# A change to a kernel

A Trainium2 kernel in raw Bass. Each change is traced through the code before it is run; then its result is given, and at the end why.

## The inputs

From the reference program:

~~~python
kernel_name = 'mk_flamingo_gated_d1_seqx_r8_16f9f3'
~~~

The reference program's inputs, by name, type and shape:

~~~text
x: float32 [8, 128, 512]
ctx_4096: float32 [8, 128, 512]
mask_BxSxS2_bk0: bool [8, 128, 128]
g_xattn: float32 [1]
g_ffn: float32 [1]
L0_xattn_position_bias: float32 [32, 128, 128]
L0_xattn_ln_weight: float32 [512]
L0_xattn_w_q: float32 [4096, 512]
L0_xattn_w_k: float32 [4096, 512]
L0_xattn_w_v: float32 [4096, 512]
L0_xattn_w_out: float32 [512, 4096]
L0_ffn_weight: float32 [512, 512]
L0_ffn_weight_scale: float32 [1]
L0_ffn_bias: float32 [512]
~~~

## The kernel

This version passes the check below. Parts that the changes do not touch are left out, as marked.

~~~python
from contextlib import ExitStack
import concourse.bass as bass
from concourse import mybir
ALU = mybir.AluOpType
ACT = mybir.ActivationFunctionType
F32 = mybir.dt.float32
F32R = mybir.dt.float32r
BF16 = mybir.dt.bfloat16
U8 = mybir.dt.uint8
P = 128
BANKS = 8
EPS = 1e-5
# ... lines 13 to 16 left out
class Part:
    def __init__(self, steps, first_step, first_split):
# ... lines 19 to 21 left out
        self.index = {step: n for n, step in enumerate(steps)}
        self.splits = [sum(s[0] not in UNSPLIT for s in steps[:n + 1]) for n in range(len(steps))]
    def bank(self, step):
        return (self.first_step + self.index[step]) % BANKS
    def done(self, step, i=0):
        return self.first_step + self.index[step] + 1 + i * len(self.steps)
    def split(self, step, i=0):
        return self.first_split + self.splits[self.index[step]] + i * self.splits[-1]
    def fillable(self, step, *operands, i=0):
        n = max([self.index[step] - BANKS + 1] + [self.index[s] + 1 for s in operands])
        return max(self.first_step + n, 0) + i * len(self.steps)
def flamingo_layer(nc, x, ctx_rows, mask, g_xattn, g_ffn, pos_bias, ln_weight, w_q, w_k, w_v, w_out,
                   w_ffn, w_ffn_scale, ffn_bias, out):
    B, L, D = x.shape
    HD = w_q.shape[0]
    H = HD // P
    C = D // P
    PAIRS = H // 2
    LOOPS = PAIRS - 2
    HB = B // 2
    assert L == P and D == 4 * P and HB * P == 512
# ... lines 43 to 57 stand in the diff
        ("V", j) for j in range(B // 2)]
    PROJECTIONS = ([("Q", 0, 0), ("Q", 0, 1)] + quarters("A", 0) + quarters("S", 0)
                   + [("Q", 1, 0), ("Q", 1, 1)] + quarters("A", 1)
                   + quarters("S", 1) + [("V", j) for j in range(B // 2)])
    BODY = PROJECTIONS + [("O", b) for b in range(B)]
    TAIL = [("LO", b) for b in range(6)] + [("YT", 0), ("LO", 6), ("LO", 7)]
    for b in range(1, B):
        TAIL += [("YT", b), ("F", b - 1)]
    TAIL += [("F", B - 1)]
    EPILOGUE = (PROJECTIONS[:12] + [("TF", j) for j in range(C)] + PROJECTIONS[12:]
# ... lines 68 to 73 left out
    assert len(ENTRY) % BANKS == 0 and len(BODY) % BANKS == 0 and len(BODY_UNITS) % 2 == 0
# ... lines 75 to 84 left out
    with ExitStack() as stack:
        def sb(name, shape, dtype):
            return stack.enter_context(nc.sbuf_tensor(name, shape, dtype))
        def sem(name):
            return stack.enter_context(nc.semaphore(name))
        banks = [stack.enter_context(nc.psum_tensor(f"bank{k}", [P, 512], F32)) for k in range(BANKS)]
# ... lines 91 to 93 left out
        ctxT = halves("ctxT", [P, C, B * P])
        wqT = halves("wqT", [P, C, P])
        wvT = halves("wvT", [P, C, 2 * P])
        def layout(*tensors):
            with ExitStack() as scope:
                return [scope.enter_context(nc.sbuf_tensor(*tensor)) for tensor in tensors]
        ctx_area, t_rows, tT_whole, kw_whole, _, kw_sets, kw_sums, _, xT_f32, _, staged, gathered = layout(
            ("ctx_area", [P, B, D], F32), ("t_rows", [P, HB, 4, 2 * P], F32),
            ("tT", [P, 2, 4, 2, 512], F32R), ("kw", [P, 2, 7, 2, P], F32R), ("kw_pad", [P, 512], F32),
            ("kw_sets", [P, 2, 5, 2, P], F32), ("kw_sums", [P, 3, 2, P], F32), ("sum_pad2", [P, 256], F32),
            ("xT_f32", [P, 2, D], F32), ("kept_pad", [P, 1024], F32),
            ("staged", [P, 4, 512], F32), ("gathered", [P, 4, 512], F32))
        xT_whole, attnT_whole, v_whole, pT_whole, woT_whole, qT_whole, attn_sum, attn_part, kT, scores_area = layout(
            ("xT", [P, 2, C, B * P], F32R), ("attnT", [P, 2, 2, B * P], F32R), ("v", [P, 2, B, 2 * P], F32R),
# ... lines 108 to 114 left out
        xT, attnT, v, pT, woT, qT, tT, kw = [
# ... lines 116 to 128 left out
        weight_f32 = sb("weight_f32", [P, 2, C, P], F32)
# ... lines 130 to 155 left out
        std = sb("std", [P, B], F32)
        rstd = sb("rstd", [P, B], F32)
        sqrt_dummy = sb("sqrt_dummy", [P, 1], F32)
        hvar = sb("hvar", [P, B], F32)
        rms = sb("rms", [P, B], F32)
        rrms = sb("rrms", [P, B], F32)
        shift = sb("shift", [P, B], F32)
        neg_mean = sb("neg_mean", [P, B], F32)
        bank_full = sem("bank_full")
# ... lines 165 to 183 stand in the diff
        u4_made = sem("u4_made")
        key_blocks = ("C11", "C12", "C21", "C22")
        block_ready = {name: sem(f"ready_{name}") for name in key_blocks}
        block_stored = {name: sem(f"stored_{name}") for name in key_blocks}
        keys_landed = [sem(f"keys_landed{s}") for s in range(2)]
        k_hi_ready = sem("k_hi_ready")
        k_ready = sem("k_ready")
        bounds_set = sem("bounds_set")
        ctx_landed = [sem(f"ctx_landed{b}") for b in range(B)]
# ... lines 193 to 253 left out
        def target(part, step):
            kind, n = step[0], step[1]
            bank = banks[part.bank(step)][:, :]
            four = bank.rearrange("p (c n) -> p c n", c=C)
            if kind == "TF":
                return [t[:, :, n * P:(n + 1) * P] for t in wfT] + [four]
            if kind == "PT":
                return [t[:, n * HB:(n + 1) * HB, :] for t in pT] + [four]
            if kind == "V":
                return [t[:, 2 * n:2 * n + 2, :] for t in v] + [bank.rearrange("p (b n) -> p b n", b=2)]
            assert kind == "Q"
            half = step[2]
# ... lines 266 to 272 stand in the diff
            rows_at = slice(b * P, (b + 1) * P)
            if kind == "TT":
                return [t[:, 2 * turn[2]:2 * turn[2] + 2, :, rows_at].rearrange("p t c n -> p (t c) n")
                        for t in tT] + [bank]
            return [t[:, :, rows_at] for t in ctxT] + [bank]
        def x_target(b):
            return [xT_f32[:, b % 2, :].rearrange("p (c n) -> p c n", c=C)] + [
                t[:, :, b * P:(b + 1) * P] for t in xT]
        def key_weights(name, u):
            whole = ("A11", "A12", "A21", "A22", "S4")
            if name in whole:
                return kw_sets[:, u % 2, whole.index(name), :, :]
            return kw_sums[:, ("S3", "S2", "S1").index(name), :, :]
# ... lines 286 to 291 stand in the diff
                flat, at = kw_sums[:, 0:1, :, :], slice(4, 5)
            else:
# ... lines 294 to 300 stand in the diff
        def weight_unit(units, unit):
            kind, s, _ = unit
            flat = weight_f32[:, (units.first_step + units.index[unit]) % 2, :, :]
            if kind in ("TO", "TP"):
                return raw_o[:, s, :].rearrange("p (c n) -> p c n", n=P), flat, *[
                    t[:, s, :].rearrange("p (c n) -> p c n", n=P) for t in (woT if kind == "TO" else woT_of_last)]
            if kind == "TV":
                return raw_v[:, :, s * P:(s + 1) * P], flat, *[t[:, :, s * P:(s + 1) * P] for t in wvT]
            return raw_q[:, :, s * P:(s + 1) * P], flat, *wqT
        def y_target(b):
            return [t[:, :, b * P:(b + 1) * P] for t in ctxT] + [
                banks[tail.bank(("YT", b))][:, :].rearrange("p (c n) -> p c n", c=C)]
        def blocks(part, step):
            bank = banks[part.bank(step)][:, :].rearrange("p (b t n) -> p b t n", b=2, t=2)
# ... lines 315 to 319 left out
        def pT_halves(half):
            return [pT_f32[:, half, :].rearrange("p (b n) -> p b n", b=HB)] + [
                t[:, half * HB:(half + 1) * HB, :] for t in pT]
        block = stack.enter_context(nc.Block())
        @block.sync
        def _(sp):
# ... lines 326 to 328 left out
            def load_q(pair):
                load_blocks(raw_q.rearrange("p c (k a) -> p c k a", a=32), lambda g: wq_blocks[pair, g], wq_landed)
            def load_k(pair):
                load_blocks(raw_k.rearrange("p c (k a) -> p c k a", a=32), lambda g: wk_blocks[pair, g], wk_landed)
            def load_v(pair):
                load_blocks(raw_v.rearrange("p c (k a) -> p c k a", a=32), lambda g: wv_blocks[pair, g], wv_landed)
            def load_o(pair):
                for s in range(2):
                    load_blocks(raw_o[:, s, :].rearrange("p (k a) -> p k a", a=32),
                                lambda g: wo_blocks[pair, g, :, s], wo_landed)
            def load_ctx(b):
                sp.dma_start(ctx_tile[b], ctx_rows[b]).then_inc(ctx_landed[b], 16)
            def load_keys(pair, s):
                sp.dma_start(kept_area[:, s, 1, :], keys[2 * pair + s]).then_inc(keys_landed[s], 16)
# ... lines 343 to 347 left out
                if b >= 2:
                    sp.wait_ge(xT_split, b - 1)
                for j in range(4):
                    sp.dma_start(xT_f32[32 * j:32 * (j + 1), b % 2, :].rearrange("p (c i q) -> p c i q", i=4, q=32),
                                 blocked_x[b].rearrange("(i p) (c j q) -> j p c i q", p=32, j=4, q=32)[j]
                                 ).then_inc(xT_landed[b % 2], 16)
            def store_block(name, u):
                s, half = int(name[1]) - 1, int(name[2]) - 1
                sp.wait_ge(block_ready[name], u + 1)
# ... lines 357 to 367 stand in the diff
                sp.dma_start(acc[:, 2 * j:2 * j + 2, :],
                             x[2 * j:2 * j + 2].rearrange("b p d -> p b d")).then_inc(x_landed[j], 16)
            sp.wait_ge(kw_turned, 4)
            load_k(2)
            sp.dma_start(ln_row, ln_weight.partition_broadcast(P)).then_inc(ln_landed, 16)
            sp.dma_start(mask_u8[:, :, :], mask.rearrange("b q k -> q b k")).then_inc(mask_landed, 16)
            sp.dma_start(pos[:, :, :], pos_pairs[0]).then_inc(pos_landed, 16)
# ... lines 375 to 381 stand in the diff
                    store_x_blocks(u - 5)
                if u + 3 < UNITS:
                    sp.wait_ge(kw_turned, 2 * (u + 3))
                    load_k(u + 3)
                store_block("C21", u)
                if 6 <= u < 6 + B:
                    load_xT(u - 6)
                store_block("C12", u)
                if u == 3:
                    load_q(0)
                    load_v(0)
                if u == UNITS - 6:
                    for name in key_blocks:
                        sp.wait_ge(block_stored[name], 16)
                    load_keys(0, 0)
                if u == UNITS - 2:
                    sp.wait_ge(kw_turned, 2 * UNITS)
# ... lines 399 to 401 left out
            for name in key_blocks:
                sp.wait_ge(block_stored[name], 16 * UNITS)
            load_keys(0, 1)
            def load_pos(pair):
                sp.wait_ge(bias_ready, 2 * pair)
                sp.dma_start(pos[:, :, :], pos_pairs[pair]).then_inc(pos_landed, 16)
            def transpose_blocks(pair, s):
                head = 2 * pair + s
# ... lines 410 to 449 left out
            sp.wait_ge(bank_full, epi.done(("TF", C - 1)))
# ... lines 451 to 462 left out
        def _(pool):
# ... lines 464 to 477 left out
            def normalize_probs(head, halves=(0, 1)):
                for half in halves:
                    pool.wait_ge(recips_ready, 2 * head + half + 1)
                    part = probs[:, half * HB:(half + 1) * HB, :]
                    factor = recips[:, half * HB:(half + 1) * HB].unsqueeze(2).to_broadcast([P, HB, P])
                    nc.gpsimd.tensor_tensor(part, part, factor, ALU.mult).then_inc(probs_ready, 1)
            def weight_lo(units, unit, i=0):
                _, flat, hi, lo = weight_unit(units, unit)
                pool.wait_ge(w_hi_ready, units.done(unit, i))
                nc.gpsimd.tensor_tensor(lo, flat, hi.bitcast(F32), ALU.subtract).then_inc(w_ready, 1)
# ... lines 488 to 497 left out
            def t_rows_of(b):
                near, far = ctx_tile[b], ctx_tile[b + HB]
                pool.wait_ge(ctx_landed[b], 16)
                pool.wait_ge(ctx_landed[b + HB], 16)
                half = D // 2
                for at, one, other, made in ((1, far[:, 0:half], near[:, 0:half], 0),
                                             (2, far[:, half:D], far[:, 0:half], 0),
                                             (0, far[:, half:D], t_rows[:, b, 1, :], 1),
                                             (3, near[:, half:D], t_rows[:, b, 0, :], 3)):
                    if made:
                        pool.wait_ge(t_rows_made[b], made)
                    nc.gpsimd.tensor_tensor(t_rows[:, b, at, :], one, other,
                                            ALU.subtract).then_inc(t_rows_made[b], 1)
            def sum_key_weights(name, u):
                one, other, op = {"S1": ("A21", "A22", ALU.add), "S2": ("S1", "A11", ALU.subtract),
# ... lines 513 to 543 stand in the diff
                    for group in ("A1", "S21", "S3"):
                        key_weights_lo(group, u + 1)
                if u == UNITS - 2:
                    weight_lo(entry_units, ("TQ", 0, 0))
                if u == UNITS - 1:
# ... lines 549 to 555 stand in the diff
            keys_lo_of(1, 0)
            add_bias_and_mask(1, 16, entry.done(("S", 0, 3)))
            normalize_probs(0)
            keys_lo_of(0, 1)
            weight_lo(entry_units, ("TQ", 0, 1))
            add_bias_and_mask(0, 32, entry.done(("S", 1, 3)))
            normalize_probs(1)
            transposed_probs_lo(0, 0)
            transposed_probs_lo(0, 1)
# ... lines 565 to 627 left out
        def _(act):
# ... lines 629 to 631 left out
            def split_hi(part, step, i=0):
                hi, _, bank = target(part, step)
                act.wait_ge(bank_full, part.done(step, i))
                nc.scalar.activation(hi, bank, ACT.Copy).then_inc(hi_ready, 1)
            def weight_hi(units, unit, last_use=None, i=0):
                _, flat, hi, _ = weight_unit(units, unit)
# ... lines 638 to 640 left out
                nc.scalar.activation(hi, flat, ACT.Copy).then_inc(w_hi_ready, 1)
            def attention_part(part, step, i=0):
# ... lines 643 to 646 left out
                nc.scalar.activation(attn_part[:, j % 2, :, :], blocks(part, step)[1],
                                     ACT.Copy).then_inc(attn_part_ready, 1)
            def attention_hi(part, step, i=0):
                act.wait_ge(evacuated, part.done(step, i))
                nc.scalar.activation(attn_slot(step)[0], attn_sum[:, step[2], :, :],
                                     ACT.Copy).then_inc(attn_hi_ready, 1)
# ... lines 653 to 665 left out
            def transposed_probs_hi(head, half, last_read):
# ... lines 667 to 670 left out
                nc.scalar.activation(hi, whole, ACT.Copy).then_inc(pT_hi_ready, 1)
            def exps(head, halves=(0, 1)):
                for half in halves:
                    act.wait_ge(max_ready, 2 * head + half + 1)
                    for b in range(half * HB, (half + 1) * HB):
# ... lines 676 to 680 left out
                nc.scalar.activation(acc[:, b, :], acc[:, b, :], ACT.Identity,
                                     scale=rstd[:, b:b + 1], bias=shift[:, b:b + 1]).then_inc(x_normalized, 1)
            def turn_hi(turn):
                hi, _, bank = turn_target(turn)
                act.wait_ge(turned, turn_index[turn] + 1)
                nc.scalar.activation(hi, bank, ACT.Copy).then_inc(turned_hi, 1)
            def xT_hi(b):
                whole, hi, _ = x_target(b)
                act.wait_ge(xT_landed[b % 2], 64 * (b // 2) + 64)
# ... lines 690 to 718 stand in the diff
                    act.wait_ge(var_ready, 1)
                    nc.scalar.activation(std[:, :], var_eps[:, :], ACT.Sqrt).then_inc(std_ready, 1)
                if u == 4:
                    act.wait_ge(var_ready, 2)
# ... lines 723 to 728 stand in the diff
                    key_weights_hi("S3", u + 1)
                    key_weights_hi("A22S4", u + 1)
                if 7 <= u < 7 + B:
                    xT_hi(u - 7)
                if u == UNITS - 3:
                    act.wait_ge(gates_landed, 32)
                    nc.scalar.activation(tanhs[:, :], gates[:, :], ACT.Tanh).then_inc(tanh_ready, 1)
                    weight_hi(entry_units, ("TQ", 0, 0))
                if u == UNITS - 2:
                    weight_hi(entry_units, ("TV", 0, 0))
                if u == UNITS - 1:
# ... lines 740 to 800 left out
            for j in range(C):
                hi, _, bank = target(epi, ("TF", j))
                act.wait_ge(bank_full, epi.done(("TF", j)))
                nc.scalar.activation(hi, bank, ACT.Copy, scale=scale_col[:, 0:1]).then_inc(hi_ready, 1)
# ... lines 805 to 816 left out
            def gate_acc(b):
                act.wait_ge(evacuated, epi.done(("O", b)))
                nc.scalar.activation(acc[:, b, :], acc[:, b, :], ACT.Copy,
# ... lines 820 to 827 left out
            def tail_std(b):
# ... lines 829 to 831 left out
                nc.scalar.activation(neg_mean[:, b:b + 1], mean_var[:, b, 0:1], ACT.Copy,
                                     scale=-1.0).then_inc(mean_negated, 1)
            def tail_rows(b):
                act.wait_ge(norm_ready, b + 1)
                act.wait_ge(mean_negated, b + 1)
                nc.scalar.activation(shift[:, b:b + 1], neg_mean[:, b:b + 1], ACT.Copy,
# ... lines 838 to 843 left out
            def split_y_hi(b):
                hi, _, bank = y_target(b)
                act.wait_ge(bank_full, tail.done(("YT", b)))
                nc.scalar.activation(hi, bank, ACT.Copy).then_inc(y_hi_ready, 1)
# ... lines 848 to 871 left out
        def _(pe):
            def transpose_chunks(bank, tile_of, n=C):
# ... lines 874 to 876 left out
            def products(bank, pairs):
                n = 3 * len(pairs)
                m = 0
                for stationary, moving in pairs:
                    for s, t in ((0, 0), (0, 1), (1, 0)):
                        last = nc.tensor.matmul(bank, stationary[s], moving[t], start=(m == 0), stop=(m == n - 1))
                        m += 1
                return last
            def both(pair, pick):
                return [pick(t) for t in pair]
            def project(part, step, i, *operands):
                half = step[2]
                pe.wait_ge(evacuated, part.fillable(step, *operands, i=i))
                products(banks[part.bank(step)][:, :],
                         [(both(wqT, lambda t: t[:, c, :]),
                           both(xT, lambda t: t[:, c, half * 512:(half + 1) * 512]))
                          for c in range(C)]).then_inc(bank_full, 1)
            def values(part, j, i, *operands):
                step = ("V", j)
                pe.wait_ge(evacuated, part.fillable(step, *operands, i=i))
                for b in (2 * j, 2 * j + 1):
                    last = products(banks[part.bank(step)][:, (b % 2) * 2 * P:(b % 2 + 1) * 2 * P],
                                    [(both(ctxT, lambda t: t[:, c, b * P:(b + 1) * P]),
                                      both(wvT, lambda t: t[:, c, :])) for c in range(C)])
# ... lines 901 to 904 left out
            def scores(part, s, j, pair, i=0):
                step = ("S", s, j)
                pe.wait_ge(evacuated, part.fillable(step, ("Q", s, j // 2), i=i))
                pe.wait_ge(k_ready, 4 * pair + 2 * s + j // 2 + 1)
                for b in (2 * j, 2 * j + 1):
                    last = two_pass(banks[part.bank(step)][:, (b % 2) * 2 * P:(b % 2 + 1) * 2 * P],
                                    both(qT, lambda t: t[:, b * P:(b + 1) * P]),
                                    kT[:, s, :, b * P:(b + 1) * P])
                last.then_inc(bank_full, 1)
            def attend(part, step, head, i=0):
# ... lines 915 to 921 left out
                for b in (2 * j, 2 * j + 1):
                    last = two_pass(banks[part.bank(step)][:, (b % 2) * 2 * P:(b % 2 + 1) * 2 * P],
                                    both(v, lambda t: t[:, b, s * P:(s + 1) * P]),
                                    pT_whole[:, :, b, :])
                last.then_inc(bank_full, 1)
            def project_out(part, step, attn, wo, i=0):
                b = step[1]
                pe.wait_ge(evacuated, part.fillable(step, i=i))
                products(banks[part.bank(step)][:, :],
                         [(both(attn, lambda t: t[:, s, b * P:(b + 1) * P]),
                           both(wo, lambda t: t[:, s, :])) for s in range(2)]).then_inc(bank_full, 1)
            pe.wait_ge(ident_ready, 1)
            def turn(step):
                n, kind, b = turn_index[step], step[0], step[1]
                if kind == "CT":
# ... lines 937 to 944 stand in the diff
            def ctx_quarter(inner, half):
                return lambda t, c: t[:, 2 * inner + c, half * 512:(half + 1) * 512]
            OPERANDS = {1: ("A11", ctxT, ctx_quarter(0, 0)), 2: ("A12", ctxT, ctx_quarter(1, 0)),
                        3: ("S4", ctxT, ctx_quarter(1, 1)), 4: ("A22", tT, lambda t, c: t[:, 3, c, :]),
# ... lines 949 to 961 stand in the diff
                for c in range(2):
                    for s, t in ((0, 0), (0, 1), (1, 0)):
                        last = nc.tensor.matmul(product_bank(product, u), kw[s][:, w, c, :], quarter(rows_T[t], c),
# ... lines 965 to 977 stand in the diff
            pe.wait_ge(w_ready, entry_units.done(("TQ", 0, 0)))
            project(entry, ("Q", 0, 0), 0)
            project(entry, ("Q", 0, 1), 0)
            pe.wait_ge(block_ready["C21"], UNITS)
            pe.wait_ge(block_ready["C12"], UNITS)
            for j in range(B // 2):
                scores(entry, 0, j, 0)
            pe.wait_ge(w_ready, entry_units.done(("TQ", 1, 0)))
# ... lines 986 to 1022 left out
            for j in range(C):
                pe.wait_ge(wf_landed[j // 2], 16)
                pe.wait_ge(evacuated, epi.fillable(("TF", j)))
                transpose_chunks(banks[epi.bank(("TF", j))],
# ... lines 1027 to 1038 left out
            for half in range(2):
# ... lines 1040 to 1042 left out
                transpose_chunks(banks[epi.bank(step)],
                                 lambda c: probs[:, half * HB + c, :]).then_inc(bank_full, 1)
# ... lines 1045 to 1051 left out
            def bank_freed(n):
                if n < BANKS:
                    pe.wait_ge(evacuated, tail.first_step + n - BANKS + 1)
                else:
                    kind, b = TAIL[n - BANKS]
                    pe.wait_ge({"LO": rows_added, "YT": y_split, "F": finished}[kind], b + 1)
            for n, (kind, b) in enumerate(TAIL):
                step = (kind, b)
                bank_freed(n)
                if kind == "LO":
                    pe.wait_ge(attn_ready, 4 * (H - 1) + b // 2 + 1)
                    products(banks[tail.bank(step)][:, :],
                             [(both(last_attnT, lambda t: t[:, s, b * P:(b + 1) * P]),
                               both(woT_of_last, lambda t: t[:, s, :])) for s in range(2)]).then_inc(bank_full, 1)
                elif kind == "YT":
                    pe.wait_ge(y_ready, b + 1)
                    transpose_chunks(banks[tail.bank(step)],
                                     lambda c: y_tile[b % 6][:, c * P:(c + 1) * P]).then_inc(bank_full, 1)
                else:
                    pe.wait_ge(y_split, b + 1)
                    products(banks[tail.bank(step)][:, :],
                             [(both(ctxT, lambda t: t[:, c, b * P:(b + 1) * P]),
                               both(wfT, lambda t: t[:, c, :])) for c in range(C)]).then_inc(bank_full, 1)
        @block.vector
        def _(dve):
# ... lines 1077 to 1085 left out
            def transpose_weights(units, unit, landed, i=0):
                source, flat, _, _ = weight_unit(units, unit)
                dve.wait_ge({"TQ": wq_landed, "TV": wv_landed, "TO": wo_landed, "TP": wo_landed}[unit[0]], landed)
                if units is not entry_units or units.index[unit] >= 2:
                    dve.wait_ge(w_ready, units.done(unit, i) - 2)
                nc.vector.transpose(flat, source).then_inc(w_transposed, 1)
            def score_steps(part, s, i, head):
# ... lines 1093 to 1097 left out
                    nc.vector.tensor_tensor(probs[:, 2 * j:2 * j + 2, :], blocks(part, ("S", s, j))[1],
                                            biases[:, 2 * j:2 * j + 2, :], ALU.add).then_inc(score_half_ready, 1)
                def add_first(j):
                    dve.wait_ge(score_half_ready, 4 * head + j + 1)
                    nc.vector.tensor_tensor(probs[:, 2 * j:2 * j + 2, :], blocks(part, ("S", s, j))[0],
                                            probs[:, 2 * j:2 * j + 2, :], ALU.add).then_inc(evacuated, 1)
                def maximum(half):
                    cols = slice(half * HB, (half + 1) * HB)
# ... lines 1106 to 1124 left out
            def block_probs(head, half, first=False):
# ... lines 1126 to 1129 left out
                nc.vector.transpose(blocked[:, half, :].rearrange("p (b n) -> p b n", b=HB),
                                    probs[:, half * HB:(half + 1) * HB, :]).then_inc(probs_blocked, 1)
            def invert_sums(head, half):
                cols = slice(half * HB, (half + 1) * HB)
# ... lines 1134 to 1138 left out
            def accumulate(part, step, i=0):
                b = step[1]
                dve.wait_ge(bank_full, part.done(step, i))
                nc.vector.tensor_tensor(acc[:, b, :], banks[part.bank(step)][:, :], acc[:, b, :],
                                        ALU.add).then_inc(evacuated, 1)
            def turn_lo(turn):
                _, lo, bank = turn_target(turn)
                hi = turn_target(turn)[0]
                dve.wait_ge(turned_hi, turn_index[turn] + 1)
                nc.vector.tensor_tensor(lo, bank, hi.bitcast(F32), ALU.subtract).then_inc(turned_split, 1)
            def t_rows_of(b):
                near, far = ctx_tile[b], ctx_tile[b + HB]
                dve.wait_ge(ctx_landed[b], 16)
                dve.wait_ge(ctx_landed[b + HB], 16)
                half = D // 2
                for at, one, other, made in ((1, far[:, 0:half], near[:, 0:half], 0),
                                             (2, far[:, half:D], far[:, 0:half], 0),
                                             (0, far[:, half:D], t_rows[:, b, 1, :], 1),
                                             (3, near[:, half:D], t_rows[:, b, 0, :], 3)):
                    if made:
                        dve.wait_ge(t_rows_made[b], made)
                    nc.vector.tensor_tensor(t_rows[:, b, at, :], one, other,
# ... lines 1161 to 1179 stand in the diff
                    dve.wait_ge(x_landed[b // 2], 16)
                nc.vector.bn_stats(stats[:, b, :], acc[:, b, :]).then_inc(dve_chain, 1)
                links[0] += 1
            def variance():
                dve.wait_ge(dve_chain, links[0])
                for b in range(B):
                    nc.vector.bn_aggr(mean_var[:, b, :], stats[:, b, :]).then_inc(dve_chain, 1)
                    links[0] += 1
                dve.wait_ge(dve_chain, links[0])
# ... lines 1189 to 1204 left out
                                               scalar=rrms[:, b:b + 1], in1=ln_row,
                                               op0=ALU.mult, op1=ALU.mult).then_inc(ln_rows_ready, 1)
            def block_rows(b):
                dve.wait_ge(ln_rows_ready, b + 1)
                if b >= 1:
                    dve.wait_ge(x_blocks_stored, 16 * b)
                nc.vector.transpose(x_blocks, rows[:, b % 2, :]).then_inc(x_blocked, 1)
            def xT_lo(b):
# ... lines 1213 to 1233 stand in the diff
                add_product(7, u, u2, u2_made, u3, u3_made)
                add_to_block("C22", 5, u, u3, u3_made)
                if u + 2 < UNITS:
                    turn_key_weights(u + 2)
# ... lines 1238 to 1244 stand in the diff
                if u == 3:
                    norm_factors()
                    dve.wait_ge(mask_landed, 16)
                    nc.vector.tensor_scalar(mask_add[:, :, :], mask_u8[:, :, :], -MASKED, MASKED,
                                            ALU.mult, ALU.add).then_inc(mask_ready, 1)
                if u == 4:
                    rms_factors()
                    dve.wait_ge(ln_landed, 16)
                if 4 <= u < 4 + B:
                    weigh_rows(u - 4)
                if 7 <= u < 7 + B:
                    xT_lo(u - 7)
                if 4 <= u < 4 + B:
                    block_rows(u - 4)
                if u == UNITS - 4:
                    transpose_weights(entry_units, ("TQ", 0, 0), 64)
                if u == UNITS - 3:
                    transpose_weights(entry_units, ("TV", 0, 0), 64)
                if u == UNITS - 2:
# ... lines 1264 to 1343 left out
            for j in range(C):
# ... lines 1345 to 1365 left out
            def add_gated(b):
# ... lines 1367 to 1369 left out
                nc.vector.scalar_tensor_tensor(out=acc[:, b, :], in0=banks[tail.bank(step)][:, :],
# ... lines 1371 to 1391 left out
            def finish(b):
# ... lines 1393 to 1395 left out
                nc.vector.scalar_tensor_tensor(out=out_rows[b], in0=banks[tail.bank(step)][:, :],
# ... lines 1397 to 1446 left out
~~~

## The check

Each version is built for the chip and then run in the instruction-level simulator with its race detector on. The run must end, and the outputs must be finite and agree with the reference within bounds. A version can fail by a data race, a semaphore race, a deadlock, NaN or inf, wrong values, a read of memory that it has not written, or a refusal by the build. The simulator fills memory that was never written with NaN and refuses most reads of bytes that still belong to an earlier tile. The race detector takes semaphore waits and drains, with what follows from them, as order. Queue order serves between TensorE's matmuls and transposes, except in the row-tile case below; on another engine it does not order a compute instruction's write after an earlier compute instruction's read, whatever the distance. It also counts as data races, when nothing orders them, two engines on one PSUM bank and 32-partition quadrant, reads included; two matmuls from different row tiles of one tiling mode into one bank and quadrant; and two Pool instructions in which different Q7 cores both read or both write the same 16 partitions, the cores being counted from each operand's start partition. A wait on an engine's compute instruction covers its earlier compute instructions. Most reads of SBUF or PSUM bytes last written under another tensor's name are refused, padding included.

## Change 1, to the kernel above

~~~diff
--- before.py
+++ after.py
@@ -43,15 +43,11 @@
     UNITS = PAIRS
     PRODUCTS = [1, 2, 6, 5, 7, 4, 3]
     KEY_WEIGHTS = ["A11", "A12", "S2", "S1", "S3", "A22", "S4"]
-    TURNS = []
-    for b in range(HB):
-        TURNS += [("CT", b), ("CT", b + HB)]
-        if b >= 1:
-            TURNS += [("TT", b - 1, 0), ("TT", b - 1, 1)]
-    TURNS += [("TT", HB - 1, 0), ("TT", HB - 1, 1)]
-    CONTEXT_TURNS = len(TURNS)
+    TT_ORDER = [0, 3, 1, 2]
+    TURNS = [("CT", b) for b in range(B)] + [("TT", b, pair) for b in TT_ORDER for pair in range(2)]
     turn_index = {turn: n for n, turn in enumerate(TURNS)}
-    CONTEXT_IN = turn_index[("CT", B - 1)] + 1
+    PLAIN = ["C11", "C21", "C12", "C22"]
+    PLAIN_BANK = {"C11": 1, "C21": 2, "C22": 3, "C12": 0}
     def quarters(kind, s):
         return [(kind, s, j) for j in range(B // 2)]
     ENTRY = [("Q", 0, 0), ("Q", 0, 1)] + quarters("S", 0) + [("Q", 1, 0), ("Q", 1, 1)] + quarters("S", 1) + [
@@ -165,19 +161,20 @@
         hi_ready = sem("hi_ready")
         evacuated = sem("evacuated")
         turned = sem("turned")
+        turned_hi = sem("turned_hi")
+        turned_split = sem("turned_split")
+        t_rows_made = [sem(f"t_rows_made{b}") for b in range(HB)]
+        kw_turned = sem("kw_turned")
         x_blocked = sem("x_blocked")
         x_blocks_stored = sem("x_blocks_stored")
         xT_landed = [sem(f"xT_landed{n}") for n in range(2)]
         xT_hi_ready = sem("xT_hi_ready")
         xT_split = sem("xT_split")
-        turned_hi = sem("turned_hi")
-        turned_split = sem("turned_split")
-        t_rows_made = [sem(f"t_rows_made{b}") for b in range(HB)]
-        kw_turned = sem("kw_turned")
         sums_made = sem("sums_made")
         kw_hi = {name: sem(f"kw_hi_{name}") for name in ("A1", "S21", "S3", "A22S4")}
         kw_ready = {name: sem(f"kw_ready_{name}") for name in ("A1", "S21", "S3", "A22S4")}
         product_done = [None] + [sem(f"product{n}_done") for n in range(1, 8)]
+        plain_done = sem("plain_done")
         p1_copied = sem("p1_copied")
         u2_made = sem("u2_made")
         u3_made = sem("u3_made")
@@ -266,7 +263,7 @@
             return [t[:, half * 512:(half + 1) * 512] for t in qT] + [bank]
         def turn_bank(turn):
             n = turn_index[turn]
-            return banks[n % BANKS]
+            return banks[n if n < B else HB + n % HB]
         def turn_target(turn):
             kind, b = turn[0], turn[1]
             bank = turn_bank(turn)[:, :].rearrange("p (c n) -> p c n", c=C)
@@ -286,6 +283,8 @@
         def key_weight_group(group, u):
             if group == "A1":
                 flat, at = kw_sets[:, u % 2, 0:2, :, :], slice(0, 2)
+            elif group == "S21" and u == 0:
+                flat, at = kw_sets[:, 0, 2:4, :, :], slice(2, 4)
             elif group == "S21":
                 flat, at = kw_sums[:, 1:3, :, :], slice(2, 4)
             elif group == "S3":
@@ -294,7 +293,7 @@
                 flat, at = kw_sets[:, u % 2, 3:5, :, :], slice(5, 7)
             return [t.rearrange("p w c n -> p (w c n)") for t in (flat, kw[0][:, at], kw[1][:, at])]
         def product_bank(product, u):
-            return banks[(len(PRODUCTS) * u + PRODUCTS.index(product)) % 6][:, :]
+            return banks[(len(PRODUCTS) * (u - 1) + PRODUCTS.index(product) + 1) % 6][:, :]
         def key_half(s, half):
             at = slice(half * 512, (half + 1) * 512)
             return kept_area[:, s, 1, at], kT[:, s, 0, at], kT[:, s, 1, at]
@@ -357,11 +356,10 @@
                 sp.dma_start(keys[2 * u + s, :, half * 512:(half + 1) * 512],
                              staged[:, key_blocks.index(name), :]).then_inc(block_stored[name], 16)
             load_ctx(0)
-            load_ctx(HB)
+            load_ctx(1)
             load_k(0)
-            for b in range(1, HB):
+            for b in range(2, B):
                 load_ctx(b)
-                load_ctx(b + HB)
             sp.wait_ge(kw_turned, 2)
             load_k(1)
             for j in range(B // 2):
@@ -375,7 +373,13 @@
             sp.dma_start(gates[:, 0:1], g_xattn.partition_broadcast(P)).then_inc(gates_landed, 16)
             sp.dma_start(gates[:, 1:2], g_ffn.partition_broadcast(P)).then_inc(gates_landed, 16)
             sp.dma_start(scale_col[:, :], w_ffn_scale.partition_broadcast(P)).then_inc(scale_landed, 16)
-            for u in range(UNITS):
+            store_block("C11", 0)
+            store_block("C21", 0)
+            sp.wait_ge(kw_turned, 6)
+            load_k(3)
+            store_block("C12", 0)
+            store_block("C22", 0)
+            for u in range(1, UNITS):
                 store_block("C11", u)
                 store_block("C22", u)
                 if 5 <= u < 5 + B:
@@ -513,31 +517,31 @@
                                   "S3": ("A11", "A21", ALU.subtract), "S4": ("A12", "S2", ALU.subtract)}[name]
                 if name == "S1":
                     pool.wait_ge(kw_turned, 2 * u + 2)
-                if u >= 1 and name in ("S1", "S3"):
-                    pool.wait_ge(kw_ready["S21" if name == "S1" else "S3"], u)
-                if u >= 2 and name == "S4":
-                    pool.wait_ge(kw_ready["A22S4"], u - 1)
+                    pool.wait_ge(kw_ready["S21"], u)
+                if u >= 2 and name == "S3":
+                    pool.wait_ge(kw_ready["S3"], u - 1)
+                if u >= 3 and name == "S4":
+                    pool.wait_ge(kw_ready["A22S4"], u - 2)
                 if name in ("S2", "S4"):
-                    pool.wait_ge(sums_made, 4 * u + (1 if name == "S2" else 2))
+                    pool.wait_ge(sums_made, 4 * u - 4 + (1 if name == "S2" else 2))
                 nc.gpsimd.tensor_tensor(key_weights(name, u), key_weights(one, u), key_weights(other, u),
                                         op).then_inc(sums_made, 1)
             def key_weights_lo(group, u):
                 flat, hi, lo = key_weight_group(group, u)
-                pool.wait_ge(kw_hi[group], u + 1)
+                pool.wait_ge(kw_hi[group], u + 1 if group in ("A1", "S21") else u)
                 nc.gpsimd.tensor_tensor(lo, flat, hi.bitcast(F32), ALU.subtract).then_inc(kw_ready[group], 1)
             def keys_lo_of(s, pair):
                 for half in range(2):
                     landed, hi, lo = key_half(s, half)
                     pool.wait_ge(k_hi_ready, 4 * pair + 2 * s + half + 1)
                     nc.gpsimd.tensor_tensor(lo, landed, hi.bitcast(F32), ALU.subtract).then_inc(k_ready, 1)
+            key_weights_lo("A1", 0)
+            key_weights_lo("S21", 0)
+            t_rows_of(0)
             t_rows_of(1)
-            t_rows_of(2)
-            for name in ("S1", "S2", "S3", "S4"):
-                sum_key_weights(name, 0)
-            for group in ("A1", "S21", "S3"):
-                key_weights_lo(group, 0)
             for u in range(UNITS):
-                key_weights_lo("A22S4", u)
+                if u >= 1:
+                    key_weights_lo("A22S4", u)
                 if u + 1 < UNITS:
                     for name in ("S1", "S2", "S3", "S4"):
                         sum_key_weights(name, u + 1)
@@ -549,7 +553,7 @@
                     keys_lo_of(0, 0)
             weight_lo(entry_units, ("TV", 0, 0))
             pool.wait_ge(mask_ready, 1)
-            pool.wait_ge(u3_made, UNITS)
+            pool.wait_ge(u3_made, UNITS - 1)
             add_bias_and_mask(0, 16)
             weight_lo(entry_units, ("TV", 1, 0))
             weight_lo(entry_units, ("TQ", 1, 0))
@@ -690,29 +694,49 @@
                 nc.scalar.activation(hi, whole, ACT.Copy).then_inc(xT_hi_ready, 1)
             def key_weights_hi(group, u):
                 flat, hi, _ = key_weight_group(group, u)
-                act.wait_ge(*{"A1": (kw_turned, 2 * u + 1), "S21": (sums_made, 4 * u + 2),
-                              "S3": (sums_made, 4 * u + 3), "A22S4": (sums_made, 4 * u + 4)}[group])
-                if u >= 1:
-                    act.wait_ge(product_done[{"A1": 2, "S21": 5, "S3": 7, "A22S4": 3}[group]], u)
+                if u == 0:
+                    act.wait_ge(kw_turned, {"A1": 1, "S21": 2}[group])
+                else:
+                    act.wait_ge(*{"A1": (kw_turned, 2 * u + 1), "S21": (sums_made, 4 * u - 2),
+                                  "S3": (sums_made, 4 * u - 1), "A22S4": (sums_made, 4 * u)}[group])
+                if u == 1 and group in ("A1", "S21"):
+                    act.wait_ge(plain_done, PLAIN.index("C12" if group == "A1" else "C22") + 1)
+                if u >= 2:
+                    act.wait_ge(product_done[{"A1": 2, "S21": 5, "S3": 7, "A22S4": 3}[group]], u - 1)
                 nc.scalar.activation(hi, flat, ACT.Copy).then_inc(kw_hi[group], 1)
             def copy_p1(u):
-                act.wait_ge(product_done[1], u + 1)
-                if u >= 1:
-                    act.wait_ge(u2_made, u)
+                act.wait_ge(product_done[1], u)
+                if u >= 2:
+                    act.wait_ge(u2_made, u - 1)
                 nc.scalar.activation(p1, product_bank(1, u), ACT.Copy).then_inc(p1_copied, 1)
+            def copy_plain(name):
+                act.wait_ge(plain_done, PLAIN.index(name) + 1)
+                nc.scalar.activation(staged[:, key_blocks.index(name), :], banks[PLAIN_BANK[name]][:, :],
+                                     ACT.Copy).then_inc(block_ready[name], 1)
             def keys_hi(s, pair):
                 for half in range(2):
                     landed, hi, _ = key_half(s, half)
                     act.wait_ge(keys_landed[s], 16 * pair + 16)
                     nc.scalar.activation(hi, landed, ACT.Copy).then_inc(k_hi_ready, 1)
-            for turn in TURNS[:CONTEXT_TURNS]:
-                if turn == ("TT", 2, 0):
-                    key_weights_hi("A1", 0)
-                turn_hi(turn)
-            for group in ("S21", "S3", "A22S4"):
-                key_weights_hi(group, 0)
+            turn_hi(("CT", 0))
+            turn_hi(("CT", 1))
+            key_weights_hi("A1", 0)
+            turn_hi(("CT", 2))
+            turn_hi(("CT", 3))
+            key_weights_hi("S21", 0)
+            for b in range(HB, B):
+                turn_hi(("CT", b))
+            copy_plain("C11")
+            for pair in range(2):
+                turn_hi(("TT", TT_ORDER[0], pair))
+            copy_plain("C21")
+            for b in TT_ORDER[1:3]:
+                for pair in range(2):
+                    turn_hi(("TT", b, pair))
+            copy_plain("C12")
             for u in range(UNITS):
-                copy_p1(u)
+                if u >= 1:
+                    copy_p1(u)
                 if u + 1 < UNITS:
                     key_weights_hi("A1", u + 1)
                 if u == 3:
@@ -723,6 +747,10 @@
                     nc.scalar.activation(rms[:, :], hvar[:, :], ACT.Sqrt).then_inc(std_ready, 1)
                 if 4 <= u < 4 + B:
                     normalize_x(u - 4)
+                if u == 0:
+                    for pair in range(2):
+                        turn_hi(("TT", TT_ORDER[3], pair))
+                    copy_plain("C22")
                 if u + 1 < UNITS:
                     key_weights_hi("S21", u + 1)
                 if u + 1 < UNITS:
@@ -937,8 +965,8 @@
                     pe.wait_ge(ctx_landed[b], 16)
                 else:
                     pe.wait_ge(t_rows_made[b], 4)
-                if n >= BANKS:
-                    pe.wait_ge(turned_split, n - BANKS + 1)
+                if n >= B:
+                    pe.wait_ge(turned_split, n - HB + 1)
                 tile_of = {"CT": lambda c: ctx_tile[b][:, c * P:(c + 1) * P],
                            "TT": lambda c: t_rows[:, b, 2 * step[-1] + c // 2, c % 2 * P:(c % 2 + 1) * P]}[kind]
                 transpose_chunks(turn_bank(step), tile_of).then_inc(turned, 1)
@@ -949,13 +977,15 @@
                         5: ("S1", tT, lambda t, c: t[:, 1, c, :]), 6: ("S2", tT, lambda t, c: t[:, 0, c, :]),
                         7: ("S3", tT, lambda t, c: t[:, 2, c, :])}
             def multiply(product, u):
-                group, used, value = {1: ("A1", block_ready["C11"], u), 2: ("A1", u2_made, u),
-                                      6: ("S21", block_ready["C22"], u), 5: ("S21", u3_made, u),
+                group, used, value = {1: ("A1", block_ready["C11"], u), 2: ("A1", u2_made, u - 1),
+                                      6: ("S21", block_ready["C22"], u), 5: ("S21", u3_made, u - 1),
                                       7: ("S3", block_ready["C21"], u), 4: ("A22S4", block_ready["C12"], u),
-                                      3: ("A22S4", p1_copied, u + 1)}[product]
-                pe.wait_ge(kw_ready[group], u + 1)
+                                      3: ("A22S4", p1_copied, u)}[product]
+                pe.wait_ge(kw_ready[group], u + 1 if group in ("A1", "S21") else u)
                 if value >= 1:
                     pe.wait_ge(used, value)
+                elif product == 2:
+                    pe.wait_ge(block_ready["C21"], 1)
                 name, rows_T, quarter = OPERANDS[product]
                 w = KEY_WEIGHTS.index(name)
                 m = 0
@@ -965,13 +995,33 @@
                                                 start=(m == 0), stop=(m == 5))
                         m += 1
                 last.then_inc(product_done[product], 1)
-            for step in TURNS[:CONTEXT_TURNS]:
-                turn(step)
-            pe.wait_ge(turned_split, CONTEXT_IN)
-            for u in range(UNITS):
+            def multiply_plain(name):
+                s, half = int(name[1]) - 1, int(name[2]) - 1
+                pe.wait_ge(kw_ready["S21" if s else "A1"], 1)
+                pe.wait_ge(turned_split, (half + 1) * HB)
+                products(banks[PLAIN_BANK[name]][:, :],
+                         [(both(kw, lambda t: t[:, 2 * s + c // 2, c % 2, :]),
+                           both(ctxT, lambda t: t[:, c, half * 512:(half + 1) * 512]))
+                          for c in range(C)]).then_inc(plain_done, 1)
+            for b in range(6):
+                turn(("CT", b))
+            multiply_plain("C11")
+            turn(("CT", 6))
+            turn(("CT", 7))
+            multiply_plain("C21")
+            for pair in range(2):
+                turn(("TT", TT_ORDER[0], pair))
+            multiply_plain("C12")
+            for b in TT_ORDER[1:3]:
+                for pair in range(2):
+                    turn(("TT", b, pair))
+            multiply_plain("C22")
+            for pair in range(2):
+                turn(("TT", TT_ORDER[3], pair))
+            for u in range(1, UNITS):
                 for product in PRODUCTS:
-                    if u == 0 and product == 6:
-                        pe.wait_ge(turned_split, CONTEXT_TURNS)
+                    if u == 1 and product == 6:
+                        pe.wait_ge(turned_split, len(TURNS))
                     multiply(product, u)
             pe.wait_ge(block_ready["C22"], UNITS)
             pe.wait_ge(xT_split, B)
@@ -1161,19 +1211,20 @@
                                             ALU.subtract).then_inc(t_rows_made[b], 1)
             def turn_key_weights(u):
                 dve.wait_ge(wk_landed, 64 * (u + 1))
-                if u >= 2:
-                    dve.wait_ge(kw_ready["A22S4"], u - 1)
-                    dve.wait_ge(sums_made, 4 * (u - 1))
+                if u == 2:
+                    dve.wait_ge(kw_ready["S21"], 1)
+                if u >= 3:
+                    dve.wait_ge(kw_ready["A22S4"], u - 2)
+                    dve.wait_ge(sums_made, 4 * (u - 2))
                 for s in range(2):
                     nc.vector.transpose(kw_sets[:, u % 2, 2 * s:2 * s + 2, :, :].rearrange("p w c n -> p (w c) n"),
                                         raw_k[:, :, s * P:(s + 1) * P]).then_inc(kw_turned, 1)
             def add_product(product, u, rest, rest_made, total, made):
-                dve.wait_ge(product_done[product], u + 1)
-                dve.wait_ge(rest_made, u + 1)
+                dve.wait_ge(product_done[product], u)
+                dve.wait_ge(rest_made, u)
                 nc.vector.tensor_tensor(total, product_bank(product, u), rest, ALU.add).then_inc(made, 1)
             def add_to_block(name, product, u, rest, rest_made):
-                if u >= 1:
-                    dve.wait_ge(block_stored[name], 16 * u)
+                dve.wait_ge(block_stored[name], 16 * u)
                 add_product(product, u, rest, rest_made, staged[:, key_blocks.index(name), :], block_ready[name])
             def row_stats(b):
                 if b % 2 == 0:
@@ -1213,21 +1264,22 @@
                 whole, hi, lo = x_target(b)
                 dve.wait_ge(xT_hi_ready, b + 1)
                 nc.vector.tensor_tensor(lo, whole, hi.bitcast(F32), ALU.subtract).then_inc(xT_split, 1)
-            t_rows_of(0)
             turn_lo(("CT", 0))
-            turn_lo(("CT", HB))
+            turn_lo(("CT", 1))
             turn_key_weights(0)
-            turn_lo(("CT", 1))
-            turn_lo(("CT", HB + 1))
-            turn_lo(("TT", 0, 0))
-            turn_lo(("TT", 0, 1))
+            for b in range(2, B):
+                turn_lo(("CT", b))
             t_rows_of(3)
-            for turn in TURNS[6:CONTEXT_TURNS]:
-                if turn == ("TT", 2, 0):
-                    turn_key_weights(1)
-                turn_lo(turn)
+            for pair in range(2):
+                turn_lo(("TT", TT_ORDER[0], pair))
+            turn_key_weights(1)
+            t_rows_of(2)
+            for b in TT_ORDER[1:]:
+                for pair in range(2):
+                    turn_lo(("TT", b, pair))
+            turn_key_weights(2)
             dve.wait_ge(bounds_set, 2)
-            for u in range(UNITS):
+            for u in range(1, UNITS):
                 add_to_block("C11", 2, u, p1, p1_copied)
                 add_product(6, u, p1, p1_copied, u2, u2_made)
                 add_product(5, u, u2, u2_made, u4, u4_made)
@@ -1238,7 +1290,7 @@
                 add_to_block("C21", 4, u, u3, u3_made)
                 add_to_block("C12", 3, u, u4, u4_made)
                 if u < 3:
-                    for b in range(3 * u, min(3 * u + 3, B)):
+                    for b in range(4 * u - 4, 4 * u):
                         row_stats(b)
                 if u == 2:
                     variance()
~~~

### Trace

1. Hunks in order.
 - TURNS becomes CT 0..7, then TT in order 0,3,1,2. CONTEXT_TURNS and CONTEXT_IN go. PLAIN and PLAIN_BANK arrive.
 - Semaphores are regrouped and `plain_done` is added.
 - `turn_bank` becomes n for n<8, else 4+n%4.
 - `key_weight_group` takes S21 at u=0 from kw_sets. `product_bank` is re-indexed.
 - SP: ctx load order changes, and unit 0's stores with load_k(3) leave the loop.
 - Pool: sums_made, kw_ready and kw_hi counts shift, and unit 0 has no sums.
 - ACT: shifted counts, `copy_plain`, a new turn order.
 - PE: `multiply_plain`, new turn and multiply waits.
 - DVE: a new prologue, the loop starts at u=1, and row_stats is regrouped.

2. Turn banks. n=8..15 go to banks 4,5,6,7,4,5,6,7. PE waits `turned_split >= n-3`: n=8 waits 5 (CT4, bank 4), n=11 waits 8 (CT7, bank 7), n=12 waits 9 (turn 8, bank 4), n=15 waits 12. DVE issues turn_lo in TURNS order and each waits `turned_hi`, so both readers of the old bank are done. ACT follows the same order: CT0..7, TT0, TT3, TT1, TT2. Counts agree.

3. Plain product banks. C11 in bank 1 and C21 in bank 2 wait turned_split 4, so CT0..3 are split and banks 0..3 are free. C12 in bank 0 and C22 in bank 3 wait 8. Only banks 4..7 are in use by turns then. Each bank is used once before unit 1.

4. Plain product values. Head s uses `kw[:, 2*s + c//2, c%2]`. The transpose writes `kw_sets[:, 0, 2s:2s+2]` from four chunks, so slots 0..3 are A11, A12, A21, A22. Groups A1 (0:2) and S21 at u=0 (2:4) copy them to the same kw slots. `products` gives 12 matmuls, start on the first. Half selects 512 columns of ctxT, and the store writes keys[s, :, half]. C21 is therefore head 1, half 0, as needed. `copy_plain` uses the same staged index as the store.

5. Does kw get overwritten while PE still reads it? For u=1, A1 hi waits plain_done 3 (C12, the last A1 user) and S21 waits 4 (C22). PE runs C11, C21, C12, C22, which is PLAIN's order. S3 and A22S4 slots are new at u=1. For u=2 the waits are product_done 1, produced by unit 1. Pool's lo follows kw_hi, hence the same wait. Closed.

6. kw_sets and kw_sums.
 - turn_key_weights(2) rewrites set 0 and waits kw_ready["S21"] 1. Pool's S21 lo comes after its A1 lo, and a wait on it covers both; each lo waited for its hi on ACT.
 - turn_key_weights(3) rewrites set 1: kw_ready["A22S4"] 1 and sums_made 4, all from unit 1.
 - S1(2) waits kw_ready["S21"] 2, which is unit 1's. S3(2) waits 1. S4(3) waits 1 for set 1.
 - S2(1) waits sums_made 1, S4(1) waits 2. Hi waits are 2, 3, 4 for u=1 and 6, 7, 8 for u=2. These match four sums a unit from unit 1.

7. Product banks. q=7(u-1)+index+1, bank q%6. Unit 1 gives products 1,2,6,5,7,4,3 banks 1,2,3,4,5,0,1.
 - Product 1 waits block_ready C11 1 (bank 1 copied). Product 2 has value 0, and the elif waits C21 1 (bank 2). Product 6 waits C22 1 (bank 3) and turned_split 16. Products 5 and 7 use banks 4 and 5, freed by that. Product 4 waits C12 1 (bank 0). Product 3 waits p1_copied 1 (bank 1).
 - Unit 2 gives banks 2,3,4,5,0,1,2: C11 2 frees product 2's bank, u2_made 1 frees 6's, C22 2 frees 5's, u3_made 1 frees 7's, C21 2 frees 4's, C12 2 frees 3's, p1_copied 2 frees 1's. All match.
 - For the last unit, q differs from the old 7u+index by 6, so the bank is unchanged and the entry sees the same picture.

8. Can block_ready, now raised by ACT then DVE, race? DVE's raise at u=1 follows block_stored 16, which SP issues only after block_ready 1. PE's waits for 1 precede products that DVE's raise needs: C11's needs product 2, C21's product 4, C12's product 3, C22's product 5. Ordered. The same chain orders ACT's write of staged, the store's read and DVE's write.

9. Write after read on DVE: does u4(u) overwrite while C12(u-1) reads? add_product(5) waits u2_made u, raised by a DVE instruction issued after C12(u-1), and such a wait covers earlier ones. u3 is covered the same way. u2(u) waits product_done[6], which followed block_ready C22 u, issued after product 7's add. p1's copy waits u2_made u-1. Closed.

10. Is there a cycle at start-up?
 - SP loads everything up to load_k(0) and the contexts, then waits kw_turned 2. DVE: CT0, CT1, turn 0. ACT: CT0, CT1, A1(0), CT2, CT3, S21(0). Pool's two lows come before t_rows.
 - PE issues CT0..5, then C11 needs turned_split 4 and A1 low; none of these needs CT6.
 - ACT's copy C11 follows CT7's hi, and PE makes CT7 after C11.
 - DVE makes t_rows 3 before TT0; PE's TT3 needs it. Turn 1 needs load_k(1), issued after kw_turned 2. ACT's A1(1) needs kw_turned 3 and C12; C12 needs the CT turns, A1 low and what PE issues before it, C21 and the two TT0 turns. t_rows 2 then lets TT2 go.
 - SP waits kw_turned 6 after two stores. DVE's turn 2 needs load_k(2), issued after kw_turned 4, and TT2's hi, which ACT gives before copy C22. load_k(3) is then out before turn 3. At u=1 SP loads unit 4 after kw_turned 8. No cycle.

11. End counts. Pool waits u3_made UNITS-1, and the loop makes exactly that many. block_ready reaches UNITS: 1 plus UNITS-1. block_stored reaches 16*UNITS.

12. row_stats: u=1 gives 0..3, u=2 gives 4..7, all before `variance()` at u=2. Even b waits x_landed. Pool has t_rows 0 and 1, DVE 3 and 2, on separate semaphores. Operands are legal: ACT reads PSUM and Pool touches only SBUF. One semaphore is added; the total cannot be formed from the printed lines, nor can any hidden use of CONTEXT_TURNS be seen.

13. The riskiest new access is product 2 of unit 1 writing bank 2 after C21's plain product. The elif on `block_ready["C21"]` 1 closes it. The kw_sets rewrite at u=2 is closed by kw_ready["S21"]. No fault was found, so the forecast is that the version passes.

Verdict before the run: it passes the check (chance of passing: 88 in 100).

### Result

The version passed the check. It also gave the right result on a Trainium2 chip.

## Why change 1 passed

A near version failed with a data race:

~~~text
PsumBankConflict: PSUM bank conflict (core 0): PE WRITE(bank1) and the earlier DVE READ(bank1) both use PSUM bank 1, partitions 0-31, and nothing orders them: the earlier instruction is DVE instruction #211 and engine PE is only synchronized with DVE instructions through #210.
Prior Instruction I-4895 : DVE TensorTensor wait:S[u3_made]>=15 out=[dt.float32@staged_set+1024:[[2048, 128], [1, 512]]] in=[dt.float32@bank1_set:[[512, 128], [1, 512]], dt.float32@gathered_set:[[2048, 128], [1, 512]]] op=AluOpType.add  update:S[ready_C21]++1
[cut]
~~~

From that version to this one:

~~~diff
--- before.py
+++ after.py
@@ -48,5 +48,5 @@
     turn_index = {turn: n for n, turn in enumerate(TURNS)}
     PLAIN = ["C11", "C21", "C12", "C22"]
-    PLAIN_BANK = {"C11": 0, "C21": 1, "C22": 2, "C12": 3}
+    PLAIN_BANK = {"C11": 1, "C21": 2, "C22": 3, "C12": 0}
     def quarters(kind, s):
         return [(kind, s, j) for j in range(B // 2)]
@@ -294,5 +294,5 @@
             return [t.rearrange("p w c n -> p (w c n)") for t in (flat, kw[0][:, at], kw[1][:, at])]
         def product_bank(product, u):
-            return banks[(len(PRODUCTS) * (u - 1) + PRODUCTS.index(product)) % 6][:, :]
+            return banks[(len(PRODUCTS) * (u - 1) + PRODUCTS.index(product) + 1) % 6][:, :]
         def key_half(s, half):
             at = slice(half * 512, (half + 1) * 512)
@@ -987,6 +987,4 @@
                 elif product == 2:
                     pe.wait_ge(block_ready["C21"], 1)
-                elif product == 5:
-                    pe.wait_ge(block_ready["C12"], 1)
                 name, rows_T, quarter = OPERANDS[product]
                 w = KEY_WEIGHTS.index(name)
@@ -1292,9 +1290,10 @@
                 add_to_block("C21", 4, u, u3, u3_made)
                 add_to_block("C12", 3, u, u4, u4_made)
-                if u < 4:
-                    for b in range(3 * u - 3, min(3 * u, B)):
+                if u < 3:
+                    for b in range(4 * u - 4, 4 * u):
                         row_stats(b)
+                if u == 2:
+                    variance()
                 if u == 3:
-                    variance()
                     norm_factors()
                     dve.wait_ge(mask_landed, 16)
~~~

The riskiest place is the handover from the last unit to `ENTRY`. After the loop PE waits `block_ready["C22"], UNITS`, projects Q, and only then waits for C21 and C12. So the last C21 and C12 reads must stay off the two Q banks.

The message's `u3_made>=15` gives u=15, likely the last unit. In the near version product 4 used bank (7·14+5)%6 = 1. DVE's C21 add reads it, after the C22 add in program order, so the C22 wait does not cover it: PE knew DVE only through #210, and the read is #211. The PE write is likely `("Q", 0, 1)`; `entry`'s first step is not printed.

The `+ 1` in `product_bank` moves product 4 to bank 2 and product 3 to bank 3. Banks 0 and 1 then hold products 5 and 7, whose adds end with C22. This equals the older `7u+index` modulo 6. At the other end, `PLAIN_BANK` moves C11, C21 and C22 up one bank and C12 from bank 3 to bank 0, so unit 1 meets banks 1, 2, 3, 0 under the C11, C21, C22 and C12 waits. The rule comes from the check and the message: two engines on one bank and quadrant need a wait. The PSUM page gives the same hazard for the chip, where this version also passed.

The trace in hindsight. Step 7's last bullet decided it: the new index "differs from the old 7u+index by 6", which recounts as 7u+i−(7(u−1)+i+1) = 6, the same bank. It leaned on the unchanged entry waits and did not work out the last unit's banks, 3,4,5,0,1,2,3 in issue order; `entry`'s first step is left out. Step 13 instead ranked product 2 of unit 1 as riskiest; that access is closed, but the near run broke at the handover. The result settles step 12's doubts about the semaphore total and a hidden use of `CONTEXT_TURNS`.

To carry over. When a rotation over PSUM banks starts later or drops a round, recompute the bank of each read in the last round and check it against the first writes after the loop and the one wait that precedes them.
